# First chunk's one-hot lookup units shared between the Vector and Scalar engines

A Trainium2 kernel in raw Bass, reviewed for correctness before it was run.

## The reference

~~~python
import numpy as np
import jax
import jax.numpy as jnp
def _softmax(x, axis=-1):
    return jax.nn.softmax(x, axis=axis)
def _gelu(x):
    return jax.nn.gelu(x, approximate=True)
def _silu(x):
    return jax.nn.silu(x)
def _sigmoid(x):
    return jax.nn.sigmoid(x)
def _layernorm(x, axis=-1, eps=1e-05):
    m = jnp.mean(x, axis=axis, keepdims=True)
    v = jnp.var(x, axis=axis, keepdims=True)
    return (x - m) / jnp.sqrt(v + eps)
def _scatter_add(tgt, idx, src, axis=0):
    return tgt.at[idx].add(src)
def _segment_sum(src, seg, n):
    return jax.ops.segment_sum(src, seg, n)
kernel_name = 'mk_dlrm_tower_d1_rec_r8_9862b5'
def setup_inputs(seed: int=0):
    np.random.seed(seed)
    _w = jnp.asarray
    def _rec_inputs():
        import jax
        import jax.numpy as jnp
        _tk = jax.random.key(seed)
        dense_ctx = jax.random.normal(jax.random.fold_in(_tk, 190), (2048, 16), jnp.float32)
        ids = jnp.stack([jax.random.randint(jax.random.fold_in(_tk, 200 + f), (2048,), 0, v, jnp.int32) for f, v in enumerate([125000, 12500, 12500, 1250, 1000, 1000, 12500, 1000, 12500, 12500, 1250, 1000, 1250, 1000, 1250, 12500, 1000, 12500, 1000, 1250, 1250, 1000, 1000, 1000, 1250, 1000, 1000])], axis=1)
        tbl_0 = 0.05 * jax.random.normal(jax.random.fold_in(_tk, 500 + 0), (125000, 128), jnp.float32)
        tbl_1 = 0.05 * jax.random.normal(jax.random.fold_in(_tk, 500 + 1), (12500, 128), jnp.float32)
        tbl_2 = 0.05 * jax.random.normal(jax.random.fold_in(_tk, 500 + 2), (12500, 128), jnp.float32)
        tbl_3 = 0.05 * jax.random.normal(jax.random.fold_in(_tk, 500 + 3), (1250, 128), jnp.float32)
        tbl_4 = 0.05 * jax.random.normal(jax.random.fold_in(_tk, 500 + 4), (1000, 128), jnp.float32)
        tbl_5 = 0.05 * jax.random.normal(jax.random.fold_in(_tk, 500 + 5), (1000, 128), jnp.float32)
        tbl_6 = 0.05 * jax.random.normal(jax.random.fold_in(_tk, 500 + 6), (12500, 128), jnp.float32)
        tbl_7 = 0.05 * jax.random.normal(jax.random.fold_in(_tk, 500 + 7), (1000, 128), jnp.float32)
        tbl_8 = 0.05 * jax.random.normal(jax.random.fold_in(_tk, 500 + 8), (12500, 128), jnp.float32)
        tbl_9 = 0.05 * jax.random.normal(jax.random.fold_in(_tk, 500 + 9), (12500, 128), jnp.float32)
        tbl_10 = 0.05 * jax.random.normal(jax.random.fold_in(_tk, 500 + 10), (1250, 128), jnp.float32)
        tbl_11 = 0.05 * jax.random.normal(jax.random.fold_in(_tk, 500 + 11), (1000, 128), jnp.float32)
        tbl_12 = 0.05 * jax.random.normal(jax.random.fold_in(_tk, 500 + 12), (1250, 128), jnp.float32)
        tbl_13 = 0.05 * jax.random.normal(jax.random.fold_in(_tk, 500 + 13), (1000, 128), jnp.float32)
        tbl_14 = 0.05 * jax.random.normal(jax.random.fold_in(_tk, 500 + 14), (1250, 128), jnp.float32)
        tbl_15 = 0.05 * jax.random.normal(jax.random.fold_in(_tk, 500 + 15), (12500, 128), jnp.float32)
        tbl_16 = 0.05 * jax.random.normal(jax.random.fold_in(_tk, 500 + 16), (1000, 128), jnp.float32)
        tbl_17 = 0.05 * jax.random.normal(jax.random.fold_in(_tk, 500 + 17), (12500, 128), jnp.float32)
        tbl_18 = 0.05 * jax.random.normal(jax.random.fold_in(_tk, 500 + 18), (1000, 128), jnp.float32)
        tbl_19 = 0.05 * jax.random.normal(jax.random.fold_in(_tk, 500 + 19), (1250, 128), jnp.float32)
        tbl_20 = 0.05 * jax.random.normal(jax.random.fold_in(_tk, 500 + 20), (1250, 128), jnp.float32)
        tbl_21 = 0.05 * jax.random.normal(jax.random.fold_in(_tk, 500 + 21), (1000, 128), jnp.float32)
        tbl_22 = 0.05 * jax.random.normal(jax.random.fold_in(_tk, 500 + 22), (1000, 128), jnp.float32)
        tbl_23 = 0.05 * jax.random.normal(jax.random.fold_in(_tk, 500 + 23), (1000, 128), jnp.float32)
        tbl_24 = 0.05 * jax.random.normal(jax.random.fold_in(_tk, 500 + 24), (1250, 128), jnp.float32)
        tbl_25 = 0.05 * jax.random.normal(jax.random.fold_in(_tk, 500 + 25), (1000, 128), jnp.float32)
        tbl_26 = 0.05 * jax.random.normal(jax.random.fold_in(_tk, 500 + 26), (1000, 128), jnp.float32)
        _rk = jax.random.fold_in(_tk, 7)
        W_top1 = 0.0521996 * jax.random.normal(jax.random.fold_in(_tk, 801), (367, 512), jnp.float32)
        W_top2 = 0.0441942 * jax.random.normal(jax.random.fold_in(_tk, 802), (512, 256), jnp.float32)
        W_top3 = 0.0625 * jax.random.normal(jax.random.fold_in(_tk, 803), (256, 1), jnp.float32)
        b_top1 = jnp.zeros((512,), jnp.float32)
        b_top2 = jnp.zeros((256,), jnp.float32)
        return (dense_ctx, ids, tbl_0, tbl_1, tbl_2, tbl_3, tbl_4, tbl_5, tbl_6, tbl_7, tbl_8, tbl_9, tbl_10, tbl_11, tbl_12, tbl_13, tbl_14, tbl_15, tbl_16, tbl_17, tbl_18, tbl_19, tbl_20, tbl_21, tbl_22, tbl_23, tbl_24, tbl_25, tbl_26, W_top1, b_top1, W_top2, b_top2, W_top3)
    dense_ctx, ids, tbl_0, tbl_1, tbl_2, tbl_3, tbl_4, tbl_5, tbl_6, tbl_7, tbl_8, tbl_9, tbl_10, tbl_11, tbl_12, tbl_13, tbl_14, tbl_15, tbl_16, tbl_17, tbl_18, tbl_19, tbl_20, tbl_21, tbl_22, tbl_23, tbl_24, tbl_25, tbl_26, W_top1, b_top1, W_top2, b_top2, W_top3 = _rec_inputs()
    def _L0_rec_setup():
        import jax, jax.numpy as jnp
        import numpy as np
        key = jax.random.key(seed)
        B, F, D = (2048, 27, 128)
        inputs = jax.random.normal(key, (B, F, D), dtype=jnp.float32)
        return {'inputs': inputs, 'num_feas': F}
    _L0_rec_all = _L0_rec_setup()
    _L0_rec_in = {k: v for k, v in _L0_rec_all.items() if k in ()}
    del _L0_rec_all
    return {'dense_ctx': dense_ctx, 'ids': ids, 'tbl_0': tbl_0, 'tbl_1': tbl_1, 'tbl_2': tbl_2, 'tbl_3': tbl_3, 'tbl_4': tbl_4, 'tbl_5': tbl_5, 'tbl_6': tbl_6, 'tbl_7': tbl_7, 'tbl_8': tbl_8, 'tbl_9': tbl_9, 'tbl_10': tbl_10, 'tbl_11': tbl_11, 'tbl_12': tbl_12, 'tbl_13': tbl_13, 'tbl_14': tbl_14, 'tbl_15': tbl_15, 'tbl_16': tbl_16, 'tbl_17': tbl_17, 'tbl_18': tbl_18, 'tbl_19': tbl_19, 'tbl_20': tbl_20, 'tbl_21': tbl_21, 'tbl_22': tbl_22, 'tbl_23': tbl_23, 'tbl_24': tbl_24, 'tbl_25': tbl_25, 'tbl_26': tbl_26, 'W_top1': W_top1, 'b_top1': b_top1, 'W_top2': W_top2, 'b_top2': b_top2, 'W_top3': W_top3}
def reference(dense_ctx, ids, tbl_0, tbl_1, tbl_2, tbl_3, tbl_4, tbl_5, tbl_6, tbl_7, tbl_8, tbl_9, tbl_10, tbl_11, tbl_12, tbl_13, tbl_14, tbl_15, tbl_16, tbl_17, tbl_18, tbl_19, tbl_20, tbl_21, tbl_22, tbl_23, tbl_24, tbl_25, tbl_26, W_top1, b_top1, W_top2, b_top2, W_top3):
    import jax
    import jax.numpy as jnp
    def _L0_rec_ref(inputs, num_feas):
        import jax, jax.numpy as jnp
        import numpy as np
        dot_products = jnp.einsum('bnd,bmd->bnm', inputs, inputs)
        r, c = np.tril_indices(num_feas, k=-1)
        flat_interactions = dot_products[:, c, r]
        return flat_interactions
    e = jnp.stack([tbl_0[ids[:, 0]], tbl_1[ids[:, 1]], tbl_2[ids[:, 2]], tbl_3[ids[:, 3]], tbl_4[ids[:, 4]], tbl_5[ids[:, 5]], tbl_6[ids[:, 6]], tbl_7[ids[:, 7]], tbl_8[ids[:, 8]], tbl_9[ids[:, 9]], tbl_10[ids[:, 10]], tbl_11[ids[:, 11]], tbl_12[ids[:, 12]], tbl_13[ids[:, 13]], tbl_14[ids[:, 14]], tbl_15[ids[:, 15]], tbl_16[ids[:, 16]], tbl_17[ids[:, 17]], tbl_18[ids[:, 18]], tbl_19[ids[:, 19]], tbl_20[ids[:, 20]], tbl_21[ids[:, 21]], tbl_22[ids[:, 22]], tbl_23[ids[:, 23]], tbl_24[ids[:, 24]], tbl_25[ids[:, 25]], tbl_26[ids[:, 26]]], axis=1)
    z = _L0_rec_ref(e, 27)
    z = z.reshape(z.shape[0], -1)
    h = jnp.concatenate([z, dense_ctx], axis=1)
    h = jnp.maximum(h @ W_top1 + b_top1, 0.0)
    h = jnp.maximum(h @ W_top2 + b_top2, 0.0)
    y = h @ W_top3
    return y
_drawn_inputs = setup_inputs
def setup_inputs(seed=0):
    import zlib
    import numpy as np
    out = dict(_drawn_inputs(seed))
    spreads = {'b_top1': (0.0, 0.1), 'b_top2': (0.0, 0.1)}
    factors = {}
    for name, (base, spread) in spreads.items():
        noise = np.random.default_rng([zlib.crc32(name.encode()), seed]).standard_normal(out[name].shape)
        drawn = base * np.exp(spread * noise) if base else spread * noise
        out[name] = jnp.asarray(drawn.astype(out[name].dtype))
    for name, factor in factors.items():
        out[name] = (out[name] * factor).astype(out[name].dtype)
    return out
~~~

## The kernel before

This version passed the check below.

~~~python
import concourse.bass as bass
from concourse import mybir
from contextlib import ExitStack
BATCH = 2048
FEATURES = 27
TABLE_ROWS = [125000, 12500, 12500, 1250, 1000, 1000, 12500, 1000, 12500, 12500, 1250, 1000, 1250, 1000, 1250, 12500,
              1000, 12500, 1000, 1250, 1250, 1000, 1000, 1000, 1250, 1000, 1000]
DIM = 128
DENSE = 16
HIDDEN1 = 512
HIDDEN2 = 256
P = 128
N_LOOKUP = 10
LOOKUP_ROWS = min(TABLE_ROWS)
LOOKUP = [f for f in range(FEATURES) if TABLE_ROWS[f] == LOOKUP_ROWS][:N_LOOKUP]
GATHER = [f for f in range(FEATURES) if f not in LOOKUP]
PART_ROWS = 8
LOOKUP_PARTS = LOOKUP_ROWS // PART_ROWS
EVEN_PARTS = LOOKUP_PARTS // 16 * 16
TABLE_LOADS = 2 * 16
ORDER = GATHER + LOOKUP
CHUNK = 256
N_CHUNKS = BATCH // CHUNK
GROUP = 4
LANE = CHUNK // GROUP
HALVES = CHUNK // P
COLS = GROUP * FEATURES
HALF_LANE = LANE // HALVES
DIST = (FEATURES - 1) // 2
N_TILES = (9, 9, 8)
K_TILES = len(N_TILES)
PAIR_ROWS = N_TILES[0] * DIST
DENSE_ROWS = (P - PAIR_ROWS, DENSE - (P - PAIR_ROWS), 0)
K_ROWS = tuple(PAIR_ROWS + d for d in DENSE_ROWS)
SLOT_SIZES = (4, 4, 3, 3, 3)
SLOTS = [list(range(sum(SLOT_SIZES[:g]), sum(SLOT_SIZES[:g + 1]))) for g in range(len(SLOT_SIZES))]
N_GATHERS = HALVES * len(SLOTS)
T_PER_BANK = 4
N_GRAMS = LANE // T_PER_BANK
HALF_GRAMS = N_GRAMS // HALVES
GRAMS_EACH = N_GRAMS // 2
UNIT_ROWS = 2
UNITS_PER_TABLE = PART_ROWS // UNIT_ROWS
N_UNITS = N_LOOKUP * UNITS_PER_TABLE
UNIT_RING = 4
ID_PARTS = 5
TABLES_PER_PART = N_LOOKUP // ID_PARTS
UNITS_PER_PART = N_UNITS // ID_PARTS
LATE_PART = 4
LOOKUP_BANKS = 2
GATHER_BANKS = 2
STAGES = 4
TABLES_AHEAD = 2
LAYERS = ("split", "layer1", "layer2", "layer3")
EARLY_UNITS = 24
GRAMS_FROM, GRAMS_TO = 0.08, 0.94
LAYERS_AT = (0.40, 0.62, 0.78, 0.90)
def merged(*timed):
    return [event for at, event in sorted((pair for events in timed for pair in events), key=lambda pair: pair[0])]
def spread(events, first=0.0, end=1.0, offset=0.5):
    return [(first + (end - first) * (n + offset) / len(events), event) for n, event in enumerate(events)]
def grams_of(c, h):
    return [("gram", c, h * HALF_GRAMS + b) for b in range(HALF_GRAMS)]
def gathers_of(c, h):
    return [("gather", c, h * len(SLOTS) + g) for g in range(len(SLOTS))]
def first_order():
    return merged(spread([("unit", 0, u) for u in range(N_UNITS)]), spread(gathers_of(0, 0), 0.05, 0.75))
def half_order(c, h):
    if h == 1:
        return merged(spread([("unit", c + 1, u) for u in range(EARLY_UNITS)]), spread(gathers_of(c, 1), offset=0.6),
                      spread(grams_of(c, 0), GRAMS_FROM, GRAMS_TO))
    events = [spread([("unit", c, u) for u in range(EARLY_UNITS, N_UNITS)]), spread(gathers_of(c, 0), offset=0.6),
              spread(grams_of(c - 1, 1), GRAMS_FROM, GRAMS_TO)]
    if c > 1:
        events.append([(at, (layer, c - 2, None)) for at, layer in zip(LAYERS_AT, LAYERS)])
    return merged(*events)
def last_order():
    c = N_CHUNKS - 1
    order = merged(spread(gathers_of(c, 1), offset=0.9), spread(grams_of(c, 0), 0.0, 0.4),
                   spread([(layer, c - 1, None) for layer in LAYERS], 0.4, 0.8))
    order += grams_of(c, 1)
    return order + [(layer, c, None) for layer in LAYERS]
def dlrm_tower(nc, dense_t, ids, lookup_ids, tables, w1, b1, w2, b2, w3, y_out):
    fp32, fp32r, i32 = mybir.dt.float32, mybir.dt.float32r, mybir.dt.int32
    ALU, ACT = mybir.AluOpType, mybir.ActivationFunctionType
    o1_tiles, o2_tiles = HIDDEN1 // P, HIDDEN2 // P
    LAYER_BANKS = 2
    TILES_PER_BANK = o1_tiles // LAYER_BANKS
    with ExitStack() as ctx:
        def sbuf(name, shape, dt=fp32):
            return ctx.enter_context(nc.sbuf_tensor(name, shape, dt))
        def psum(name):
            return ctx.enter_context(nc.psum_tensor(name, [P, 512], fp32))
        def semaphore(name):
            return ctx.enter_context(nc.semaphore(name))
        x_dram = nc.dram_tensor("gram_dram", [2, FEATURES, FEATURES, GROUP, LANE], fp32, kind="Internal").ap()
        identity = sbuf("identity", [P, P])
        index = [sbuf(f"index{p}", [P, HALVES, FEATURES], i32) for p in range(2)]
        rows = [sbuf(f"rows{g}", [P, len(SLOTS[g]) * DIM]) for g in range(len(SLOTS))]
        table_hi = sbuf("table_hi", [LOOKUP_PARTS, N_LOOKUP, PART_ROWS, DIM], fp32r)
        table_lo = sbuf("table_lo", [LOOKUP_PARTS, N_LOOKUP, PART_ROWS, DIM], fp32r)
        row_number_int = sbuf("row_number_int", [P, PART_ROWS], i32)
        row_number = sbuf("row_number", [P, PART_ROWS])
        ids_all = [sbuf(f"ids_all{part}", [P, TABLES_PER_PART, CHUNK], i32) for part in range(ID_PARTS)]
        one_hot = [sbuf(f"one_hot{i}", [LOOKUP_PARTS, UNIT_ROWS, CHUNK], fp32r) for i in range(UNIT_RING)]
        emb = [sbuf(f"emb{p}", [P, LANE, FEATURES, GROUP]) for p in range(2)]
        gram = [sbuf(f"gram{h}", [COLS, FEATURES, GROUP, HALF_LANE]) for h in range(HALVES)]
        z = sbuf("z", [P, K_TILES, CHUNK])
        z_hi = sbuf("z_hi", [P, K_TILES, CHUNK], fp32r)
        z_lo = sbuf("z_lo", [P, K_TILES, CHUNK], fp32r)
        w1_hi = sbuf("w1_hi", [P, K_TILES, HIDDEN1], fp32r)
        w1_lo = sbuf("w1_lo", [P, K_TILES, HIDDEN1], fp32r)
        STAGE_COLS = STAGES * PART_ROWS * DIM
        w1_flat = emb[1][:, :, :, :].rearrange("p t f s -> p (t f s)")[:, STAGE_COLS:STAGE_COLS + K_TILES * HIDDEN1]
        w1_sb = w1_flat.rearrange("p (k o) -> p k o", k=K_TILES)
        w2_sb = sbuf("w2_sb", [P, o1_tiles, HIDDEN2])
        w3_sb = sbuf("w3_sb", [P, o2_tiles])
        b1_sb = sbuf("b1_sb", [P, o1_tiles])
        b2_sb = sbuf("b2_sb", [P, o2_tiles])
        h1_rest = sbuf("h1_rest", [P, o1_tiles - K_TILES, CHUNK])
        h1 = [z[:, k, :] for k in range(K_TILES)] + [h1_rest[:, k, :] for k in range(o1_tiles - K_TILES)]
        h2_first = sbuf("h2_first", [P, CHUNK])
        h2 = [h2_first[:, :], h1[0]]
        y_sb = h1_rest[0:1, 0, :]
        gather_ps = [psum(f"gather_ps{i}") for i in range(GATHER_BANKS)]
        lookup_ps = [psum(f"lookup_ps{i}")[:, 0:CHUNK] for i in range(LOOKUP_BANKS)]
        gram_ps = [psum(f"gram_ps{i}") for i in range(2)]
        layer_ps = [psum(f"layer_ps{i}") for i in range(LAYER_BANKS)]
        w1_in = semaphore("w1_in")
        weights_in = semaphore("weights_in")
        ident_zero = semaphore("ident_zero")
        consts_ready = semaphore("consts_ready")
        row_number_ready = semaphore("row_number_ready")
        stage_in = [semaphore(f"stage_in{i}") for i in range(STAGES)]
        table_hi_ready = semaphore("table_hi_ready")
        table_lo_ready = semaphore("table_lo_ready")
        index_ready = [semaphore(f"index_ready{p}") for p in range(2)]
        rows_in = [semaphore(f"rows_in{g}") for g in range(len(SLOTS))]
        transposed = semaphore("transposed")
        gather_out = semaphore("gather_out")
        ids_ready = [semaphore(f"ids_ready{part}") for part in range(ID_PARTS)]
        unit_ready = semaphore("unit_ready")
        unit_free = semaphore("unit_free")
        lookup_out = semaphore("lookup_out")
        gram_full = semaphore("gram_full")
        gram_out_act = semaphore("gram_out_act")
        gram_out_dve = semaphore("gram_out_dve")
        x_written = [semaphore(f"x_written{h}") for h in range(HALVES)]
        z_ready = semaphore("z_ready")
        z_cleared = semaphore("z_cleared")
        z_hi_ready = semaphore("z_hi_ready")
        z_split = semaphore("z_split")
        w1_hi_ready = semaphore("w1_hi_ready")
        w1_split = semaphore("w1_split")
        l1_full = semaphore("l1_full")
        h1_ready = semaphore("h1_ready")
        l2_full = semaphore("l2_full")
        h2_ready = semaphore("h2_ready")
        l3_full = semaphore("l3_full")
        y_ready = semaphore("y_ready")
        y_stored = semaphore("y_stored")
        sp_passed = semaphore("sp_passed")
        pool_passed = semaphore("pool_passed")
        act_passed = semaphore("act_passed")
        ROWS_FREE = len(SLOTS)
        GATHER_FREE = GATHER_BANKS
        LOOKUP_FREE = LOOKUP_BANKS
        GRAM_FREE = 1
        DMA_FREE = 16
        L1_FREE = LAYER_BANKS
        L3_FREE = 1
        W1_EVEN = PAIR_ROWS // 16 * 16 - 16
        W1_LOADS = 2 * 16 * K_TILES
        WEIGHT_LOADS = 16 * 4
        X_WRITES = 16 * GROUP
        Z_READS = 16 * (K_TILES + 3)
        def settle(engine):
            passed = {nc.sync: sp_passed, nc.gpsimd: pool_passed, nc.scalar: act_passed}
            engine.sem_inc(passed[engine], 1)
        def copy_grams(copy, b, done):
            src = gram_ps[b % 2][0:COLS, 0:T_PER_BANK * COLS].rearrange("m (t n s) -> m n s t", s=GROUP, n=FEATURES)
            h, t = b // HALF_GRAMS, b % HALF_GRAMS * T_PER_BANK
            copy(gram[h][:, :, :, t:t + T_PER_BANK], src).then_inc(done, 1)
        def stage(i):
            flat = emb[1][:, :, :, :].rearrange("p t f s -> p (t f s)")
            return flat[0:LOOKUP_PARTS, i * PART_ROWS * DIM:(i + 1) * PART_ROWS * DIM]
        first_steps = half_order(0, 1) + half_order(1, 0)
        loop_steps = [event for c in (1, 2) for event in half_order(c, 1) + half_order(c + 1, 0)]
        block = ctx.enter_context(nc.Block())
        @block.sync
        def _(sp):
            for h in range(HALVES):
                sp.sem_inc(x_written[h], DMA_FREE)
            sp.sem_inc(z_ready, DMA_FREE)
            def load_index(c, p):
                sp.dma_start(index[p][:, :, :].rearrange("p h f -> p (h f)"), ids[bass.ds(c * P, P), :]).then_inc(index_ready[p], 16)
            def load_ids(c, part):
                src = lookup_ids[bass.ds(c, 1), part, :].rearrange("c b -> (c b)")
                sp.dma_start(ids_all[part][:, :, :].rearrange("p k b -> p (k b)"), src.partition_broadcast(P)
                             ).then_inc(ids_ready[part], 16)
            def load_table(k):
                src = tables[LOOKUP[k]].rearrange("(p r) d -> p (r d)", r=PART_ROWS)
                for part in (slice(0, EVEN_PARTS), slice(EVEN_PARTS, LOOKUP_PARTS)):
                    sp.dma_start(stage(k % STAGES)[part, :], src[part, :]).then_inc(stage_in[k % STAGES], 16)
            def prefetch_ids(c, part):
                sp.wait_ge(unit_ready, (c - 1) * N_UNITS + (part + 1) * UNITS_PER_PART)
                settle(sp)
                load_ids(c, part)
            def prefetch_index(c, p):
                sp.wait_ge(transposed, (c - 1) * N_GATHERS + ROWS_FREE)
                settle(sp)
                load_index(c, p)
            def load_dense(c):
                sp.wait_ge(l3_full, c + L3_FREE)
                settle(sp)
                sp.dma_start(z[PAIR_ROWS:K_ROWS[0], 0, :],
                             dense_t[0:DENSE_ROWS[0], bass.ds(c * CHUNK, CHUNK)]).then_inc(z_ready, 16)
                sp.dma_start(z[PAIR_ROWS:K_ROWS[1], 1, :],
                             dense_t[DENSE_ROWS[0]:DENSE, bass.ds(c * CHUNK, CHUNK)]).then_inc(z_ready, 16)
            def store_grams(c, p, h):
                sp.wait_ge(gram_out_act, c * GRAMS_EACH + (h + 1) * GRAMS_EACH // HALVES + GRAM_FREE)
                sp.wait_ge(gram_out_dve, c * GRAMS_EACH + (h + 1) * GRAMS_EACH // HALVES + GRAM_FREE)
                settle(sp)
                t_half = slice(h * HALF_LANE, (h + 1) * HALF_LANE)
                for s in range(GROUP):
                    sp.dma_start(x_dram[p, :, :, s, t_half], gram[h][s:COLS:GROUP, :, s, :]).then_inc(x_written[h], 16)
            def load_pairs(c, p):
                for h in range(HALVES):
                    sp.wait_ge(x_written[h], (c + 1) * X_WRITES + DMA_FREE)
                settle(sp)
                diagonal, base = (FEATURES + 1) * CHUNK, p * FEATURES * FEATURES * CHUNK
                for k in range(K_TILES):
                    src = bass.AP(x_dram.tensor, base + sum(N_TILES[:k]) * diagonal + CHUNK,
                                  [[diagonal, N_TILES[k]], [CHUNK, DIST], [1, CHUNK]])
                    sp.dma_start(z[0:N_TILES[k] * DIST, k, :], src).then_inc(z_ready, 16)
                src = bass.AP(x_dram.tensor, base + (DIST + 1) * CHUNK, [[diagonal, DIST], [1, CHUNK]])
                sp.dma_start(z[N_TILES[2] * DIST:PAIR_ROWS, 2, :], src).then_inc(z_ready, 16)
            load_index(0, 0)
            load_table(0)
            load_ids(0, 0)
            load_table(1)
            k0 = 0
            for k in range(K_TILES):
                for part in (slice(0, W1_EVEN), slice(W1_EVEN, K_ROWS[k])):
                    sp.dma_start(w1_sb[part, k, :], w1[k0 + part.start:k0 + part.stop, :]).then_inc(w1_in, 16)
                k0 += K_ROWS[k]
            for k in range(2, STAGES):
                load_table(k)
                load_ids(0, k - 1)
            load_index(1, 1)
            for k in range(STAGES, N_LOOKUP):
                sp.wait_ge(table_hi_ready, k - STAGES + 1)
                sp.wait_ge(table_lo_ready, k - STAGES + 1)
                load_table(k)
                if k - 1 < ID_PARTS:
                    load_ids(0, k - 1)
            for part in range(ID_PARTS):
                prefetch_ids(1, part)
            sp.dma_start(w2_sb[:, :, :], w2.rearrange("(k p) o -> p k o", p=P)).then_inc(weights_in, 16)
            sp.dma_start(w3_sb[:, :], w3).then_inc(weights_in, 16)
            sp.dma_start(b1_sb[:, :], b1).then_inc(weights_in, 16)
            sp.dma_start(b2_sb[:, :], b2).then_inc(weights_in, 16)
            sp.wait_ge(z_cleared, 1)
            def next_chunk(c, p):
                prefetch_index(c + 2, p)
                for part in range(LATE_PART - 1):
                    prefetch_ids(c + 2, part)
                store_grams(c, p, 0)
                prefetch_ids(c + 2, LATE_PART - 1)
            def step(c, p):
                store_grams(c - 1, 1 - p, 1)
                for part in range(LATE_PART, ID_PARTS):
                    prefetch_ids(c + 1, part)
                load_dense(c - 1)
                load_pairs(c - 1, 1 - p)
                sp.wait_ge(z_ready, (c - 1) * Z_READS + DMA_FREE)
                next_chunk(c, p)
            next_chunk(0, 0)
            with sp.Fori(0, N_CHUNKS // 2 - 1) as i:
                step(i * 2 + 1, 1)
                step(i * 2 + 2, 0)
            last = N_CHUNKS - 1
            store_grams(last - 1, 0, 1)
            load_dense(last - 1)
            load_pairs(last - 1, 0)
            sp.wait_ge(z_ready, (last - 1) * Z_READS + DMA_FREE)
            for h in range(HALVES):
                store_grams(last, 1, h)
            load_dense(last)
            load_pairs(last, 1)
            for part in range(LATE_PART):
                sp.wait_ge(ids_ready[part], (N_CHUNKS + 1) * 16)
            sp.wait_ge(index_ready[N_CHUNKS % 2], (N_CHUNKS // 2 + 1) * 16)
            sp.wait_ge(y_stored, 16 * N_CHUNKS + DMA_FREE)
        @block.gpsimd
        def _(pool):
            def gathers(c, p, use):
                pool.wait_ge(index_ready[p], (use + 1) * 16)
                settle(pool)
                for k in range(N_GATHERS):
                    h, g = divmod(k, len(SLOTS))
                    pool.wait_ge(transposed, c * N_GATHERS + k + 1)
                    settle(pool)
                    for j, n in enumerate(SLOTS[g]):
                        f = ORDER[n]
                        pool.indirect_dma_start(
                            rows[g][:, j * DIM:(j + 1) * DIM], None, tables[f],
                            bass.IndirectOffsetOnAxis(index[p][:, h, f:f + 1], 0)).then_inc(rows_in[g], 16)
            nc.gpsimd.iota(row_number_int[:, :], [[1, PART_ROWS]], base=0, channel_multiplier=PART_ROWS
                           ).then_inc(consts_ready, 1)
            nc.gpsimd.memset(identity[:, :], 0.0).then_inc(ident_zero, 1)
            pool.wait_ge(ident_zero, 1)
            nc.gpsimd.affine_select(out=identity[:, :], in_=identity[:, :], compare_op=ALU.not_equal, fill=1.0,
                                    base=0, pattern=[[-1, P]], channel_multiplier=1).then_inc(consts_ready, 1)
            with pool.Fori(0, N_CHUNKS // 2) as i:
                gathers(i * 2, 0, i)
                gathers(i * 2 + 1, 1, i)
        @block.tensor
        def _(pe):
            pe.sem_inc(transposed, ROWS_FREE)
            pe.sem_inc(unit_free, UNIT_RING)
            pe.sem_inc(l1_full, L1_FREE)
            pe.sem_inc(l3_full, L3_FREE)
            def gather(c, k):
                g = k % len(SLOTS)
                pe.wait_ge(rows_in[g], (c * HALVES + k // len(SLOTS) + 1) * 16 * len(SLOTS[g]))
                pe.wait_ge(gather_out, c * N_GATHERS + k + 1)
                for j in range(len(SLOTS[g])):
                    last = nc.tensor.transpose(gather_ps[k % GATHER_BANKS][:, j * P:(j + 1) * P],
                                               rows[g][:, j * DIM:(j + 1) * DIM], identity[:, :])
                last.then_inc(transposed, 1)
            def lookup_unit(c, u):
                k, part = divmod(u, UNITS_PER_TABLE)
                if part == 0:
                    pe.wait_ge(lookup_out, c * N_LOOKUP + k + 1)
                pe.wait_ge(unit_ready, c * N_UNITS + u + 1)
                for r in range(UNIT_ROWS):
                    row = part * UNIT_ROWS + r
                    for table in (table_hi, table_lo):
                        last = nc.tensor.matmul(lookup_ps[k % LOOKUP_BANKS], table[:, k, row, :],
                                                one_hot[u % UNIT_RING][:, r, :],
                                                start=(row == 0 and table is table_hi),
                                                stop=(row == PART_ROWS - 1 and table is table_lo))
                last.then_inc(unit_free, 1)
            def gram_bank(c, p, b):
                if b % HALF_GRAMS == 0:
                    h = b // HALF_GRAMS
                    pe.wait_ge(gather_out, (c * HALVES + h + 1) * len(SLOTS) + GATHER_FREE)
                    pe.wait_ge(lookup_out, (c + 1) * N_LOOKUP + LOOKUP_FREE)
                pe.wait_ge(gram_out_dve if b % 2 else gram_out_act, c * GRAMS_EACH + b // 2 + 1)
                for t in range(T_PER_BANK):
                    group = emb[p][:, b * T_PER_BANK + t, :, :].rearrange("d f s -> d (f s)")
                    last = nc.tensor.matmul(gram_ps[b % 2][0:COLS, t * COLS:(t + 1) * COLS], group, group,
                                            start=True, stop=True)
                last.then_inc(gram_full, 1)
            def layer1(c):
                pe.wait_ge(z_split, c + 1)
                pe.wait_ge(y_ready, c + 1)
                for bank in range(LAYER_BANKS):
                    for j in range(TILES_PER_BANK):
                        o = bank * TILES_PER_BANK + j
                        halves = ((w1_hi, z_hi), (w1_hi, z_lo), (w1_lo, z_hi))
                        products = [(k, w_half, z_half) for k in range(K_TILES) for w_half, z_half in halves]
                        for n, (k, w_half, z_half) in enumerate(products):
                            last = nc.tensor.matmul(layer_ps[bank][:, j * CHUNK:(j + 1) * CHUNK],
                                                    w_half[0:K_ROWS[k], k, o * P:(o + 1) * P],
                                                    z_half[0:K_ROWS[k], k, :],
                                                    start=(n == 0), stop=(n == len(products) - 1))
                    last.then_inc(l1_full, 1)
            def layer2(c):
                for o in range(o2_tiles):
                    for k in range(o1_tiles):
                        if o == 0 and k % TILES_PER_BANK == 0:
                            pe.wait_ge(h1_ready, c * LAYER_BANKS + k // TILES_PER_BANK + 1)
                        last = nc.tensor.matmul(layer_ps[o][:, 0:CHUNK], w2_sb[:, k, o * P:(o + 1) * P], h1[k],
                                                start=(k == 0), stop=(k == o1_tiles - 1))
                    last.then_inc(l2_full, 1)
            def layer3(c):
                for k in range(o2_tiles):
                    pe.wait_ge(h2_ready, c * o2_tiles + k + 1)
                    last = nc.tensor.matmul(layer_ps[0][0:1, 0:CHUNK], w3_sb[:, k:k + 1], h2[k],
                                            start=(k == 0), stop=(k == o2_tiles - 1))
                last.then_inc(l3_full, 1)
            def run(c0, p0, order):
                for what, c, k in order:
                    if what == "gram":
                        gram_bank(c0 + c, (p0 + c) % 2, k)
                    elif what == "gather":
                        gather(c0 + c, k)
                    elif what == "unit":
                        lookup_unit(c0 + c, k)
                    elif what == "layer1":
                        layer1(c0 + c)
                    elif what == "layer2":
                        layer2(c0 + c)
                    elif what == "layer3":
                        layer3(c0 + c)
            pe.wait_ge(consts_ready, 2)
            for what, c, k in first_order():
                if what == "gather":
                    gather(c, k)
                else:
                    if c == 0 and k % UNITS_PER_TABLE == 0:
                        pe.wait_ge(table_hi_ready, k // UNITS_PER_TABLE + 1)
                        pe.wait_ge(table_lo_ready, k // UNITS_PER_TABLE + 1)
                    lookup_unit(c, k)
            run(0, 0, first_steps)
            pe.wait_ge(weights_in, WEIGHT_LOADS)
            pe.wait_ge(w1_split, 1)
            with pe.Fori(0, N_CHUNKS // 2 - 1) as i:
                run(i * 2, 0, loop_steps)
            run(0, 0, last_order())
        @block.scalar
        def _(act):
            act.sem_inc(gather_out, GATHER_FREE)
            act.sem_inc(lookup_out, LOOKUP_FREE)
            act.sem_inc(gram_out_act, GRAM_FREE)
            act.sem_inc(y_ready, 1)
            act.sem_inc(y_stored, DMA_FREE)
            def copy_gather(c, p, k):
                h, g = divmod(k, len(SLOTS))
                n0, n = SLOTS[g][0], len(SLOTS[g])
                act.wait_ge(transposed, c * N_GATHERS + k + 1 + ROWS_FREE)
                dst = emb[p][:, h * HALF_LANE:(h + 1) * HALF_LANE, n0:n0 + n, :].rearrange("d t f s -> d f t s")
                src = gather_ps[k % GATHER_BANKS][:, 0:n * P].rearrange("d (f t s) -> d f t s", f=n, s=GROUP)
                nc.scalar.activation(dst, src, ACT.Copy).then_inc(gather_out, 1)
            def copy_lookup(c, p, k):
                act.wait_ge(unit_free, c * N_UNITS + (k + 1) * UNITS_PER_TABLE + UNIT_RING)
                src = lookup_ps[k % LOOKUP_BANKS].rearrange("d (t s) -> d t s", s=GROUP)
                nc.scalar.activation(emb[p][:, :, len(GATHER) + k, :], src, ACT.Copy).then_inc(lookup_out, 1)
            def relu1(c):
                act.wait_ge(y_stored, c * 16 + DMA_FREE)
                for bank in range(LAYER_BANKS):
                    act.wait_ge(l1_full, c * LAYER_BANKS + bank + 1 + L1_FREE)
                    for j in range(TILES_PER_BANK):
                        o = bank * TILES_PER_BANK + j
                        last = nc.scalar.activation(h1[o], layer_ps[bank][:, j * CHUNK:(j + 1) * CHUNK],
                                                    ACT.Relu, bias=b1_sb[:, o:o + 1])
                    last.then_inc(h1_ready, 1)
            def relu2(c):
                for o in range(o2_tiles):
                    act.wait_ge(l2_full, c * o2_tiles + o + 1)
                    nc.scalar.activation(h2[o], layer_ps[o][:, 0:CHUNK], ACT.Relu, bias=b2_sb[:, o:o + 1]
                                         ).then_inc(h2_ready, 1)
            def copy_y(c):
                act.wait_ge(l3_full, c + 1 + L3_FREE)
                nc.scalar.activation(y_sb, layer_ps[0][0:1, 0:CHUNK], ACT.Copy).then_inc(y_ready, 1)
                act.wait_ge(y_ready, c + 2)
                settle(act)
                act.dma_start(y_out[bass.ds(c * CHUNK, CHUNK), :].rearrange("b o -> o b"),
                              y_sb).then_inc(y_stored, 16)
            def run(c0, p0, order):
                for what, c, k in order:
                    if what == "gram":
                        if k % HALF_GRAMS == 0 and c > 0:
                            act.wait_ge(x_written[k // HALF_GRAMS], (c0 + c) * X_WRITES + DMA_FREE)
                        if k % 2 == 0:
                            act.wait_ge(gram_full, (c0 + c) * N_GRAMS + k + 1)
                            copy_grams(nc.scalar.copy, k, gram_out_act)
                    elif what == "gather":
                        copy_gather(c0 + c, (p0 + c) % 2, k)
                    elif what == "unit":
                        if k % UNITS_PER_TABLE == UNITS_PER_TABLE - 1:
                            copy_lookup(c0 + c, (p0 + c) % 2, k // UNITS_PER_TABLE)
                    elif what == "layer1":
                        relu1(c0 + c)
                    elif what == "layer2":
                        relu2(c0 + c)
                    elif what == "layer3":
                        copy_y(c0 + c)
            def table_high(k):
                act.wait_ge(stage_in[k % STAGES], (k // STAGES + 1) * TABLE_LOADS)
                nc.scalar.activation(table_hi[:, k, :, :].rearrange("p r d -> p (r d)"), stage(k % STAGES), ACT.Copy
                                     ).then_inc(table_hi_ready, 1)
            for n in range(TABLES_AHEAD):
                table_high(n)
            act.wait_ge(w1_in, W1_LOADS)
            for k in range(K_TILES):
                last = nc.scalar.activation(w1_hi[0:K_ROWS[k], k, :], w1_sb[0:K_ROWS[k], k, :], ACT.Copy)
            last.then_inc(w1_hi_ready, 1)
            for what, c, k in first_order():
                table, part = divmod(k, UNITS_PER_TABLE)
                if what == "gather":
                    copy_gather(c, c, k)
                elif part == UNITS_PER_TABLE - 1:
                    if table + TABLES_AHEAD < N_LOOKUP:
                        table_high(table + TABLES_AHEAD)
                    copy_lookup(c, c, table)
            act.wait_ge(table_lo_ready, N_LOOKUP)
            act.wait_ge(w1_split, 1)
            run(0, 0, first_steps)
            act.wait_ge(weights_in, WEIGHT_LOADS)
            with act.Fori(0, N_CHUNKS // 2 - 1) as i:
                run(i * 2, 0, loop_steps)
            run(0, 0, last_order())
        @block.vector
        def _(dve):
            dve.sem_inc(gram_out_dve, GRAM_FREE)
            def make_unit(c, u):
                k, part = divmod(u, UNITS_PER_TABLE)
                if u % UNITS_PER_PART == 0:
                    dve.wait_ge(ids_ready[u // UNITS_PER_PART], (c + 1) * 16)
                dve.wait_ge(unit_free, c * N_UNITS + u + 1)
                table_ids = ids_all[u // UNITS_PER_PART][0:LOOKUP_PARTS, k % TABLES_PER_PART, :]
                for r in range(UNIT_ROWS):
                    row = part * UNIT_ROWS + r
                    last = nc.vector.tensor_scalar(one_hot[u % UNIT_RING][:, r, :], table_ids,
                                                   row_number[0:LOOKUP_PARTS, row:row + 1], None, ALU.is_equal)
                last.then_inc(unit_ready, 1)
            def table_low(k):
                dve.wait_ge(table_hi_ready, k + 1)
                nc.vector.tensor_tensor(table_lo[:, k, :, :].rearrange("p r d -> p (r d)"), stage(k % STAGES),
                                        table_hi[:, k, :, :].rearrange("p r d -> p (r d)").bitcast(fp32),
                                        ALU.subtract).then_inc(table_lo_ready, 1)
            def split_z(c):
                dve.wait_ge(z_ready, (c + 1) * Z_READS + DMA_FREE)
                dve.wait_ge(l1_full, c * LAYER_BANKS + L1_FREE)
                nc.vector.tensor_copy(z_hi[:, :, :], z[:, :, :]).then_inc(z_hi_ready, 1)
                dve.wait_ge(z_hi_ready, c + 1)
                nc.vector.tensor_tensor(z_lo[:, :, :], z[:, :, :], z_hi[:, :, :].bitcast(fp32), ALU.subtract
                                        ).then_inc(z_split, 1)
            def run(c0, order, end=None):
                for what, c, k in order:
                    if what == "gram":
                        if k % HALF_GRAMS == 0 and c > 0:
                            dve.wait_ge(x_written[k // HALF_GRAMS], (c0 + c) * X_WRITES + DMA_FREE)
                        if k % 2 == 1:
                            dve.wait_ge(gram_full, (c0 + c) * N_GRAMS + k + 1)
                            copy_grams(nc.vector.tensor_copy, k, gram_out_dve)
                    elif what == "unit":
                        ahead, u = divmod(k + UNIT_RING, N_UNITS)
                        if end is None or (c + ahead) * N_UNITS + u < end:
                            make_unit(c0 + c + ahead, u)
                    elif what == "split":
                        split_z(c0 + c)
            nc.vector.memset(z[:, :, :], 0.0).then_inc(z_cleared, 1)
            dve.wait_ge(consts_ready, 1)
            nc.vector.tensor_copy(row_number[:, :], row_number_int[:, :]).then_inc(row_number_ready, 1)
            dve.wait_ge(row_number_ready, 1)
            for k in range(N_LOOKUP):
                if k == TABLES_AHEAD:
                    dve.wait_ge(w1_hi_ready, 1)
                    for n in range(K_TILES):
                        last = nc.vector.tensor_tensor(w1_lo[0:K_ROWS[n], n, :], w1_sb[0:K_ROWS[n], n, :],
                                                       w1_hi[0:K_ROWS[n], n, :].bitcast(fp32), ALU.subtract)
                    last.then_inc(w1_split, 1)
                table_low(k)
                for u in range(k * UNITS_PER_TABLE, (k + 1) * UNITS_PER_TABLE):
                    make_unit(0, u)
            for u in range(UNIT_RING):
                make_unit(1, u)
            run(0, first_steps)
            with dve.Fori(0, N_CHUNKS // 2 - 1) as i:
                run(i * 2, loop_steps)
            run(0, last_order(), N_CHUNKS * N_UNITS)
def layer1_row_order():
    order, dense = [], FEATURES * (FEATURES - 1) // 2
    for k in range(K_TILES):
        n0 = sum(N_TILES[:k])
        elements = [n * (FEATURES + 1) + d for n in range(n0, n0 + N_TILES[k]) for d in range(1, DIST + 1)]
        if k == 2:
            elements += [n * (FEATURES + 1) + DIST + 1 for n in range(DIST)]
        for m, n in (divmod(e, FEATURES) for e in elements):
            hi, lo = max(ORDER[n], ORDER[m]), min(ORDER[n], ORDER[m])
            order.append(hi * (hi - 1) // 2 + lo)
        order += list(range(dense, dense + DENSE_ROWS[k]))
        dense += DENSE_ROWS[k]
    return order
def kernel(**inputs):
    import numpy as np
    import concourse.bacc as bacc
    from concourse.bass_utils import run_bass_kernel_spmd
    def columns(v):
        return np.ascontiguousarray(np.asarray(v).reshape(-1, P).T)
    ids = (np.asarray(inputs["ids"]).reshape(N_CHUNKS, GROUP, LANE, FEATURES).transpose(0, 2, 1, 3)
           .reshape(N_CHUNKS, CHUNK, FEATURES))
    ids = np.concatenate([ids, ids[:1]])
    nc = bacc.Bacc("TRN2", target_bir_lowering=False, num_devices=1, dynamic_dma_scratch_size=8192)
    arrays = {
        "dense_t": np.ascontiguousarray(np.asarray(inputs["dense_ctx"]).T),
        "ids": np.ascontiguousarray(ids.reshape(N_CHUNKS + 1, HALVES, P, FEATURES).transpose(0, 2, 1, 3)
                                    .reshape((N_CHUNKS + 1) * P, HALVES * FEATURES)),
        "lookup_ids": np.ascontiguousarray(ids[:, :, LOOKUP].transpose(0, 2, 1)
                                           .reshape(N_CHUNKS + 1, ID_PARTS, TABLES_PER_PART * CHUNK)),
        "w1": np.ascontiguousarray(np.asarray(inputs["W_top1"])[layer1_row_order()]),
        "b1": columns(inputs["b_top1"]),
        "w2": np.asarray(inputs["W_top2"]),
        "b2": columns(inputs["b_top2"]),
        "w3": columns(inputs["W_top3"]),
    }
    for f in range(FEATURES):
        arrays[f"tbl_{f}"] = np.asarray(inputs[f"tbl_{f}"])
    aps = {k: nc.dram_tensor(k, v.shape, mybir.dt.from_np(v.dtype), kind="ExternalInput").ap()
           for k, v in arrays.items()}
    y = nc.dram_tensor("y", (BATCH, 1), mybir.dt.float32, kind="ExternalOutput").ap()
    dlrm_tower(nc, aps["dense_t"], aps["ids"], aps["lookup_ids"], [aps[f"tbl_{f}"] for f in range(FEATURES)],
               aps["w1"], aps["b1"], aps["w2"], aps["b2"], aps["w3"], y)
    result = run_bass_kernel_spmd(nc, [arrays], core_ids=[0])
    return result.results[0]["y"]
~~~

## The change

While the lookup tables are being loaded and split, the Vector engine has to build all forty one-hot units of chunk 0. This version gives the last unit of every table to the Scalar engine. That engine forms each row as `relu(1 - |id - row|)` with two activations and a scratch row in `h1_rest`. Separate semaphores count the Scalar engine's rows, the waits of the first chunk are renumbered, and `unit_ready` is topped up afterwards so that later chunks keep their old numbering.

~~~diff
--- before.py
+++ after.py
@@ -50,8 +50,9 @@
 LOOKUP_BANKS = 2
 GATHER_BANKS = 2
 STAGES = 4
 TABLES_AHEAD = 2
+ACT_PART = UNITS_PER_TABLE - 1
 LAYERS = ("split", "layer1", "layer2", "layer3")
 EARLY_UNITS = 24
 GRAMS_FROM, GRAMS_TO = 0.08, 0.94
 LAYERS_AT = (0.40, 0.62, 0.78, 0.90)
@@ -100,8 +101,9 @@
         table_hi = sbuf("table_hi", [LOOKUP_PARTS, N_LOOKUP, PART_ROWS, DIM], fp32r)
         table_lo = sbuf("table_lo", [LOOKUP_PARTS, N_LOOKUP, PART_ROWS, DIM], fp32r)
         row_number_int = sbuf("row_number_int", [P, PART_ROWS], i32)
         row_number = sbuf("row_number", [P, PART_ROWS])
+        minus_row_number = sbuf("minus_row_number", [P, PART_ROWS])
         ids_all = [sbuf(f"ids_all{part}", [P, TABLES_PER_PART, CHUNK], i32) for part in range(ID_PARTS)]
         one_hot = [sbuf(f"one_hot{i}", [LOOKUP_PARTS, UNIT_ROWS, CHUNK], fp32r) for i in range(UNIT_RING)]
         emb = [sbuf(f"emb{p}", [P, LANE, FEATURES, GROUP]) for p in range(2)]
         gram = [sbuf(f"gram{h}", [COLS, FEATURES, GROUP, HALF_LANE]) for h in range(HALVES)]
@@ -139,8 +141,11 @@
         transposed = semaphore("transposed")
         gather_out = semaphore("gather_out")
         ids_ready = [semaphore(f"ids_ready{part}") for part in range(ID_PARTS)]
         unit_ready = semaphore("unit_ready")
+        distance_ready = semaphore("distance_ready")
+        act_row_ready = semaphore("act_row_ready")
+        minus_row_ready = semaphore("minus_row_ready")
         unit_free = semaphore("unit_free")
         lookup_out = semaphore("lookup_out")
         gram_full = semaphore("gram_full")
         gram_out_act = semaphore("gram_out_act")
@@ -205,8 +210,13 @@
             def prefetch_ids(c, part):
                 sp.wait_ge(unit_ready, (c - 1) * N_UNITS + (part + 1) * UNITS_PER_PART)
                 settle(sp)
                 load_ids(c, part)
+            def prefetch_second_ids(part):
+                sp.wait_ge(unit_ready, (part + 1) * TABLES_PER_PART * ACT_PART)
+                sp.wait_ge(act_row_ready, (part + 1) * TABLES_PER_PART * UNIT_ROWS)
+                settle(sp)
+                load_ids(1, part)
             def prefetch_index(c, p):
                 sp.wait_ge(transposed, (c - 1) * N_GATHERS + ROWS_FREE)
                 settle(sp)
                 load_index(c, p)
@@ -254,9 +264,9 @@
                 load_table(k)
                 if k - 1 < ID_PARTS:
                     load_ids(0, k - 1)
             for part in range(ID_PARTS):
-                prefetch_ids(1, part)
+                prefetch_second_ids(part)
             sp.dma_start(w2_sb[:, :, :], w2.rearrange("(k p) o -> p k o", p=P)).then_inc(weights_in, 16)
             sp.dma_start(w3_sb[:, :], w3).then_inc(weights_in, 16)
             sp.dma_start(b1_sb[:, :], b1).then_inc(weights_in, 16)
             sp.dma_start(b2_sb[:, :], b2).then_inc(weights_in, 16)
@@ -328,13 +338,18 @@
                 for j in range(len(SLOTS[g])):
                     last = nc.tensor.transpose(gather_ps[k % GATHER_BANKS][:, j * P:(j + 1) * P],
                                                rows[g][:, j * DIM:(j + 1) * DIM], identity[:, :])
                 last.then_inc(transposed, 1)
-            def lookup_unit(c, u):
+            def lookup_unit(c, u, first=False):
                 k, part = divmod(u, UNITS_PER_TABLE)
                 if part == 0:
                     pe.wait_ge(lookup_out, c * N_LOOKUP + k + 1)
-                pe.wait_ge(unit_ready, c * N_UNITS + u + 1)
+                if first and part == ACT_PART:
+                    pe.wait_ge(act_row_ready, (k + 1) * UNIT_ROWS)
+                elif first:
+                    pe.wait_ge(unit_ready, k * ACT_PART + part + 1)
+                else:
+                    pe.wait_ge(unit_ready, c * N_UNITS + u + 1)
                 for r in range(UNIT_ROWS):
                     row = part * UNIT_ROWS + r
                     for table in (table_hi, table_lo):
                         last = nc.tensor.matmul(lookup_ps[k % LOOKUP_BANKS], table[:, k, row, :],
@@ -402,9 +417,9 @@
                 else:
                     if c == 0 and k % UNITS_PER_TABLE == 0:
                         pe.wait_ge(table_hi_ready, k // UNITS_PER_TABLE + 1)
                         pe.wait_ge(table_lo_ready, k // UNITS_PER_TABLE + 1)
-                    lookup_unit(c, k)
+                    lookup_unit(c, k, first=True)
             run(0, 0, first_steps)
             pe.wait_ge(weights_in, WEIGHT_LOADS)
             pe.wait_ge(w1_split, 1)
             with pe.Fori(0, N_CHUNKS // 2 - 1) as i:
@@ -471,18 +486,39 @@
             def table_high(k):
                 act.wait_ge(stage_in[k % STAGES], (k // STAGES + 1) * TABLE_LOADS)
                 nc.scalar.activation(table_hi[:, k, :, :].rearrange("p r d -> p (r d)"), stage(k % STAGES), ACT.Copy
                                      ).then_inc(table_hi_ready, 1)
-            for n in range(TABLES_AHEAD):
-                table_high(n)
+            def make_act_unit(k):
+                part, u = divmod(k, TABLES_PER_PART)[0], k * UNITS_PER_TABLE + ACT_PART
+                act.wait_ge(ids_ready[part], 16)
+                act.wait_ge(unit_free, u + 1)
+                distance = h1_rest[0:LOOKUP_PARTS, 0, :]
+                for r in range(UNIT_ROWS):
+                    row = ACT_PART * UNIT_ROWS + r
+                    if k * UNIT_ROWS + r > 0:
+                        act.wait_ge(act_row_ready, k * UNIT_ROWS + r)
+                    nc.scalar.activation(distance, ids_all[part][0:LOOKUP_PARTS, k % TABLES_PER_PART, :], ACT.Abs,
+                                         bias=minus_row_number[0:LOOKUP_PARTS, row:row + 1]).then_inc(distance_ready, 1)
+                    act.wait_ge(distance_ready, k * UNIT_ROWS + r + 1)
+                    last = nc.scalar.activation(one_hot[u % UNIT_RING][:, r, :], distance, ACT.Relu, bias=1.0, scale=-1.0)
+                    last.then_inc(act_row_ready, 1)
+            act.wait_ge(row_number_ready, 1)
+            nc.scalar.activation(minus_row_number[:, :], row_number[:, :], ACT.Copy, scale=-1.0
+                                 ).then_inc(minus_row_ready, 1)
+            act.wait_ge(minus_row_ready, 1)
+            table_high(0)
+            make_act_unit(0)
+            table_high(1)
             act.wait_ge(w1_in, W1_LOADS)
             for k in range(K_TILES):
                 last = nc.scalar.activation(w1_hi[0:K_ROWS[k], k, :], w1_sb[0:K_ROWS[k], k, :], ACT.Copy)
             last.then_inc(w1_hi_ready, 1)
             for what, c, k in first_order():
                 table, part = divmod(k, UNITS_PER_TABLE)
                 if what == "gather":
                     copy_gather(c, c, k)
+                elif part == 1 and table + 1 < N_LOOKUP:
+                    make_act_unit(table + 1)
                 elif part == UNITS_PER_TABLE - 1:
                     if table + TABLES_AHEAD < N_LOOKUP:
                         table_high(table + TABLES_AHEAD)
                     copy_lookup(c, c, table)
@@ -544,10 +580,11 @@
                         last = nc.vector.tensor_tensor(w1_lo[0:K_ROWS[n], n, :], w1_sb[0:K_ROWS[n], n, :],
                                                        w1_hi[0:K_ROWS[n], n, :].bitcast(fp32), ALU.subtract)
                     last.then_inc(w1_split, 1)
                 table_low(k)
-                for u in range(k * UNITS_PER_TABLE, (k + 1) * UNITS_PER_TABLE):
+                for u in range(k * UNITS_PER_TABLE, k * UNITS_PER_TABLE + ACT_PART):
                     make_unit(0, u)
+            dve.sem_inc(unit_ready, N_LOOKUP)
             for u in range(UNIT_RING):
                 make_unit(1, u)
             run(0, first_steps)
             with dve.Fori(0, N_CHUNKS // 2 - 1) as i:
~~~

## The check

The check is the build for the chip, then a run in the instruction-level simulator with its race detector on. The run must end, and the outputs must be finite and agree with the reference within bounds. The ways it can end:

A. it passes
B. a data race: two accesses to the same memory (SBUF, PSUM or DRAM) that nothing orders, a PSUM bank conflict among them
C. a semaphore race: a wait that different increments can meet, or an increment or clear that is not ordered with a wait and can change what the wait sees
D. deadlock or hang: instructions wait on each other for ever, whether the build finds the cycle, the simulator stops, or the run times out
E. NaN or inf turns up in an output or on the way
F. wrong values: finite, but they differ from the reference by more than the check allows
G. a read of memory that was never written or still holds another tile's data, or an access out of bounds
H. the build refuses the kernel: no space, an operand or instruction that the hardware rules do not allow, or a check of the builder such as low-precision accumulation
I. the chip stops the program with an error

## The review, before the run

**Ring slots: safe.** `u = 4k + 3` always lands in `one_hot[3]`, so in chunk 0 the Vector engine writes only slots 0 to 2. `act.wait_ge(unit_free, u + 1)` asks for 4k+4. With the initial 4, that means PE has finished units 0 to 4k-1, the slot's last reader included. The Vector engine's first write to slot 3, unit 3 of chunk 1, waits for 44, so unit 39 has been read.

**Scratch row: safe.** Abs writes `distance`, `distance_ready` orders the Relu read, and `act_row_ready` orders the next overwrite. `relu1` and `copy_y` use `h1_rest` much later, behind `l1_full`. PE produces that after waiting for all 20 rows.

**PE counts: the arithmetic is right.** Part 3 of table k waits for `(k + 1) * UNIT_ROWS` rows. Parts 0 to 2 wait for `3k + part + 1`.

**Reload of ids: the arithmetic is right.** `prefetch_second_ids` waits for 6(part+1) Vector units and 4(part+1) Scalar rows, which covers both tables of a part.

**Deadlock: none found.**
- `make_act_unit(t+1)` stands at table t's part-1 event and blocks until PE finishes table t.
- PE's part 3 of table t uses rows made one table earlier.
- `copy_lookup(t-1)`, `table_high(t)` and `table_high(t+1)` are already behind the Scalar engine.
- Gathers fall after units 4, 9, 15, 21 and 26. Gather 4 needs `copy_gather` 2, which the Scalar engine issues after unit 15. Gathers 0 and 1 need only the initial credit.
- The wait for `w1_hi_ready` before Vector table 2 still resolves, because `make_act_unit(0)` needs only ids part 0 and the initial ring credit.

**Numerics: safe.** Ids and row numbers are integers below 1000, so the result is exactly 1 or 0. The fp32r output is already used for `table_hi`.

**Space and operands: probably safe.** SBUF stands near 220.7 kB against 221,184 bytes with an 8 KiB scratch, and the new tensor adds 32 bytes. The int32 input and the Relu's `bias=1.0` are new forms here and carry a small build risk.

**Least trusted: `dve.sem_inc(unit_ready, N_LOOKUP)`.**
- It directly follows unit 38's two `tensor_scalar` instructions. The second of those carries the 30th `unit_ready` increment.
- Nothing waits for that increment first. The Trainium skill's PSUM page says that a sequencer-only instruction waits for earlier engine work to be dispatched, not completed. The bare increment can therefore land while unit 38 is still being written.
- The semaphore would then go 29 to 39 to 40, instead of 29 to 30 to 40. If more units are queued, it could even jump from 27 to 37.
- PE's wait for unit 38 is `unit_ready >= 9*3 + 2 + 1 = 30`, so 29 real units plus the ten satisfy it. PE could then read `one_hot[2]` unfinished.
- SP's last `prefetch_second_ids` also waits for 30 and could reload `ids_all[4]` while unit 38 still reads it. Its other wait, `act_row_ready >= 20`, does not close this. The Scalar engine's table-9 unit requires only PE units 0 to 35.
- Nothing holds the top-up until after those two waits have passed.
- Every earlier `sem_inc` on a waited semaphore is the first event of its producing engine, before any completion increment. This is the first that follows engine increments on the same semaphore.
- The kernel already treats same-engine completion as needing a wait, for example `dve.wait_ge(z_hi_ready, c + 1)`.
- A `dve.wait_ge(unit_ready, N_LOOKUP * ACT_PART)` before the top-up would close it.

From chunk 1 on the waits are 41 and above. They need the top-up and all 30 earlier increments, so they are sound. The change passes only if the detector treats the bare increment as completing in order behind Vector work.

Chances: A 36%, B 7%, C 48%, D 2%, E 0.5%, F 1%, G 1%, H 4%, I 0.5%.

Forecast: C.

## The result

The version failed with a semaphore race.

~~~text
SemaphoreRace: PE (I-996) waits for semaphore $125 unit_ready >= 28, which can be met by DVE (I-3445) (incremented it to 28) and also by DVE (I-3452) (incremented it to 40): on hardware the wait may pass after either.
~~~

## The repair

A later version passed the same check. Against the failing version:

~~~diff
--- before.py
+++ after.py
@@ -583,6 +583,7 @@
                 table_low(k)
                 for u in range(k * UNITS_PER_TABLE, k * UNITS_PER_TABLE + ACT_PART):
                     make_unit(0, u)
+            dve.wait_ge(unit_ready, N_LOOKUP * ACT_PART)
             dve.sem_inc(unit_ready, N_LOOKUP)
             for u in range(UNIT_RING):
                 make_unit(1, u)
~~~

## Why

The fault is the bare top-up after the Vector engine's chunk-0 loop:

`dve.sem_inc(unit_ready, N_LOOKUP)`

In chunk 0 the Vector engine makes parts 0 to 2 of ten tables. Each unit's increment is attached to its second `tensor_scalar`, so there are 30 of them. The top-up adds ten, which brings the count to 40, the total that later chunks expect. It is not attached to any Vector work, and no wait stands between it and the units before it.

The numbers in the message fit this. PE's chunk-0 wait is `pe.wait_ge(unit_ready, k * ACT_PART + part + 1)`. A wait for 28 is k = 9, part 0, which is unit 36. The proper increment to 28 is that of unit 36, I-3445.

After it the code emits units 37 and 38. Each is one wait on `unit_free` and two `tensor_scalar` instructions. That is six instructions, and the top-up is the seventh, which agrees with I-3452. Its value agrees too: 30 + 10 = 40.

In the simulated order the top-up came after all 30 increments. The objection is that nothing enforces that order. If the top-up lands while unit 36 is unfinished, the semaphore goes from 27 to 37, and PE's wait for 28 passes without unit 36.

The exposure is narrow, and the code shows how narrow. Unit 38 waits for `unit_free` to reach 39, which with the initial 4 means PE has finished units 0 to 34. Unit 34 itself waited for 8·3 + 2 + 1 = 27. So the semaphore stands at 27 or more when the top-up is issued. Waits up to 27 are closed, while those for 28, 29 and 30 (units 36, 37 and 38) are open. The one reported is the lowest of the three.

SP's last `prefetch_second_ids` also waits for `unit_ready` 30. By the same arithmetic the top-up can meet it early, and then `ids_all[4]` could be reloaded while units 36 to 38 still read it. Its second wait, on `act_row_ready`, concerns only the Scalar engine's rows. The message names only PE's wait, so whether the checker would also have listed SP's is not shown.

The repair adds one line:

`dve.wait_ge(unit_ready, N_LOOKUP * ACT_PART)`

Before the top-up the only increments on this semaphore are the 30 real ones, so 30 means that every one of them has landed. The top-up can then only move the count from 30 to 40, by which time the count has already reached every chunk-0 threshold on this semaphore. This is a cure and does not merely silence the check, because the missing order now exists on the engine that issues both kinds of increment.

It adds no cycle. All 30 increments come from instructions that stand ahead of the new wait in the Vector engine's own stream, and PE does not need the top-up to finish chunk 0's lookup units.

The repair leaves the Scalar engine's row building, the scratch row, the negated row numbers and the renumbered waits as they were, and that version passed. They are not part of the fault.

The evidence does not settle whether any run would actually read a half-written slot. It shows only that nothing rules this out.

## On a chip

It could do harm: the Trainium skill's PSUM page says a sequencer-only semaphore operation waits for earlier engine work to be dispatched, not completed, so the top-up can be counted while units 36 to 38 are still in the Vector queue. PE could then multiply by the old contents of `one_hot[0]`, `[1]` or `[2]`, giving wrong sums with no error. How often the timing would allow it is not shown.

## The review in hindsight

The review was right in both letter and cause. The deciding step was to ask what orders the top-up behind the increments already on the same semaphore. It found that "Nothing waits for that increment first" and then put numbers on it, including the jump "from 27 to 37". It also proposed the same wait that the repair adds.

One small difference remains. It worked the case out on PE's wait for 30 (unit 38), while the tool named the wait for 28 (unit 36). The jump from 27 to 37 already covers 28. Carrying on to unit 38's own `unit_free` wait, which forces `unit_ready` to at least 27, would have given the exact set of exposed waits: 28, 29 and 30.

It still left 36% on a pass, although no line of code ordered the increment.

## What to carry to other kernels

When work moves off an engine and a bare semaphore increment makes up the missing count, check what orders that increment behind the engine's own completion increments on the same semaphore. Program order on one engine is not enough: a sequencer-only increment follows dispatch, not completion. Here a wait for the last real count before the top-up supplied the order, because no other increment could bring the semaphore to that count. To find what is exposed without such a wait, list every wait, on any engine, whose threshold lies between the lowest count possible at the top-up and the count after it.
